# Reworked start-up and first image of the attention kernel: load order, weight folding, half-width normalisation, and a first softmax interleaved with the second score chunk

A Trainium2 kernel in raw Bass, reviewed for correctness before it was run.

## The reference

~~~python
import numpy as np
import jax
import jax.numpy as jnp
def _softmax(x, axis=-1):
    return jax.nn.softmax(x, axis=axis)
def _gelu(x):
    return jax.nn.gelu(x, approximate=True)
def _silu(x):
    return jax.nn.silu(x)
def _sigmoid(x):
    return jax.nn.sigmoid(x)
def _layernorm(x, axis=-1, eps=1e-5):
    m = jnp.mean(x, axis=axis, keepdims=True)
    v = jnp.var(x, axis=axis, keepdims=True)
    return (x - m) / jnp.sqrt(v + eps)
def _scatter_add(tgt, idx, src, axis=0):
    return tgt.at[idx].add(src)
def _segment_sum(src, seg, n):
    return jax.ops.segment_sum(src, seg, n)
kernel_name = 'mk_conv_preact_d1_conv_nhwc256_868303'
def setup_inputs(seed: int = 0):
    np.random.seed(seed)
    _w = jnp.asarray
    def _rec_inputs():
        import jax
        import jax.numpy as jnp
        _gk = jax.random.key(seed)
        x = 7.22e-05 + 1 * jax.random.normal(jax.random.fold_in(_gk, 1), (32, 32, 32, 256), jnp.float32)
        return x
    x = _rec_inputs()
    def _L0_conv_setup():
        import jax, jax.numpy as jnp
        import numpy as np
        C = 256
        key = jax.random.key(seed)
        ks = jax.random.split(key, 9)
        B, H, W = (32, 32, 32)
        s = C ** (-0.5)
        inputs = jax.random.normal(ks[0], (B, H, W, C), jnp.float32)
        Wq = jax.random.normal(ks[1], (C, C), jnp.float32) * s
        Wk = jax.random.normal(ks[2], (C, C), jnp.float32) * s
        Wv = jax.random.normal(ks[3], (C, C), jnp.float32) * s
        Wo = jax.random.normal(ks[4], (C, C), jnp.float32) * s
        bq = jnp.zeros((C,), jnp.float32)
        bk = jnp.zeros((C,), jnp.float32)
        bv = jnp.zeros((C,), jnp.float32)
        bo = jnp.zeros((C,), jnp.float32)
        return {'inputs': inputs, 'Wq': Wq, 'bq': bq, 'Wk': Wk, 'bk': bk, 'Wv': Wv, 'bv': bv, 'Wo': Wo, 'bo': bo}
    _L0_conv_all = _L0_conv_setup()
    _L0_conv_in = {k: v for k, v in _L0_conv_all.items() if k in ('Wq', 'bq', 'Wk', 'bk', 'Wv', 'bv', 'Wo', 'bo', )}
    del _L0_conv_all
    return {
        "x": x,
        "L0_conv_Wq": _L0_conv_in["Wq"],
        "L0_conv_bq": _L0_conv_in["bq"],
        "L0_conv_Wk": _L0_conv_in["Wk"],
        "L0_conv_bk": _L0_conv_in["bk"],
        "L0_conv_Wv": _L0_conv_in["Wv"],
        "L0_conv_bv": _L0_conv_in["bv"],
        "L0_conv_Wo": _L0_conv_in["Wo"],
        "L0_conv_bo": _L0_conv_in["bo"],
    }
def reference(x, L0_conv_Wq, L0_conv_bq, L0_conv_Wk, L0_conv_bk, L0_conv_Wv, L0_conv_bv, L0_conv_Wo, L0_conv_bo):
    import jax
    import jax.numpy as jnp
    def _L0_conv_ref(inputs, Wq, bq, Wk, bk, Wv, bv, Wo, bo):
        import jax, jax.numpy as jnp
        import numpy as np
        C = 256
        B, H, W, c = inputs.shape
        scale = jnp.float32(c) ** (-0.5)
        x = inputs.reshape(B, H * W, c)
        q = x @ Wq + bq
        k = x @ Wk + bk
        v = x @ Wv + bv
        scores = jnp.einsum('bnc,bmc->bnm', q, k) * scale
        attn = jax.nn.softmax(scores, axis=-1)
        attended = jnp.einsum('bnm,bmc->bnc', attn, v)
        out = attended @ Wo + bo
        return out.reshape(B, H, W, c)
    def _gn(v, G=32, eps=1e-5):
        B_, H_, W_, C_ = v.shape
        g = v.reshape(B_, H_, W_, G, C_ // G)
        m = jnp.mean(g, axis=(1, 2, 4), keepdims=True)
        s = jnp.var(g, axis=(1, 2, 4), keepdims=True)
        return ((g - m) / jnp.sqrt(s + eps)).reshape(v.shape)
    def _ln_c(v, eps=1e-6):
        m = jnp.mean(v, axis=-1, keepdims=True)
        s = jnp.var(v, axis=-1, keepdims=True)
        return (v - m) / jnp.sqrt(s + eps)
    def _ln_t(v, eps=1e-5):
        m = jnp.mean(v, axis=-1, keepdims=True)
        s = jnp.var(v, axis=-1, keepdims=True)
        return (v - m) / jnp.sqrt(s + eps)
    def _to_tokens(v):
        B_, H_, W_, C_ = v.shape
        return v.reshape(B_, H_ * W_, C_)
    def _from_tokens(t, like):
        return t.reshape(like.shape)
    x = x + _L0_conv_ref(_gn(x), L0_conv_Wq, L0_conv_bq, L0_conv_Wk, L0_conv_bk, L0_conv_Wv, L0_conv_bv, L0_conv_Wo, L0_conv_bo)
    return x
_drawn_inputs = setup_inputs
def setup_inputs(seed=0):
    import zlib
    import numpy as np
    out = dict(_drawn_inputs(seed))
    spreads = {'L0_conv_bq': (0.0, 0.8),
     'L0_conv_bk': (0.0, 0.8),
     'L0_conv_bv': (0.0, 0.1),
     'L0_conv_bo': (0.0, 0.1)}
    factors = {}
    for name, (base, spread) in spreads.items():
        noise = np.random.default_rng([zlib.crc32(name.encode()), seed]).standard_normal(out[name].shape)
        drawn = base * np.exp(spread * noise) if base else spread * noise
        out[name] = jnp.asarray(drawn.astype(out[name].dtype))
    for name, factor in factors.items():
        out[name] = (out[name] * factor).astype(out[name].dtype)
    return out
~~~

## The kernel before

This version passed the check below.

~~~python
from contextlib import ExitStack
import concourse.bass as bass
from concourse import mybir
F32 = mybir.dt.float32
F32R = mybir.dt.float32r
ALU = mybir.AluOpType
ACT = mybir.ActivationFunctionType
AX_X = mybir.AxisListType.X
P = 128
GROUPS = 32
EPS = 1e-5
def attention_kernel(nc, x, x_turned, wq, bq, wk, bk, wv, bv, wo, bo, out):
    B, H, W, C = x.shape
    N = H * W
    T = N // P
    K = C // P
    CH = 2
    Q = N // CH
    TQ = Q // P
    GC = C // GROUPS
    PIECE = 2
    NP = T // PIECE
    SQ = 32
    NQ = P // SQ
    NG = SQ // GC
    QB = Q // SQ
    SB = 4
    VC = C + 2
    SCALE = float(C) ** -0.5
    x_v = x.rearrange("b h w c -> b (h w) c").rearrange("b (p t) c -> b p t c", t=T)
    out_v = out.rearrange("b h w c -> b (h w) c").rearrange("b (p t) c -> b p t c", t=T)
    with ExitStack() as ctx:
        def sb(name, shape, dt=F32):
            return ctx.enter_context(nc.sbuf_tensor(name, shape, dt))
        def sem(name):
            return ctx.enter_context(nc.semaphore(name))
        def banks(name, n):
            return [ctx.enter_context(nc.psum_tensor(f"{name}{i}", [P, 512], F32)) for i in range(n)]
        ps_s = banks("ps_s", SB)
        ps_o = banks("ps_o", TQ)
        ps_g = [ps_o[0], ps_o[1], ps_s[2], ps_s[3]]
        ps_turn = [ps_o[0], ps_o[1], ps_s[2]]
        ps_a, ps_vo, ps_gb, ps_ob = ps_s[0], ps_s[1], ps_s[3], ps_o[3]
        ident = sb("ident", [P, P])
        ones = sb("ones", [P, P])
        minus_half = sb("minus_half", [P, NG])
        a_hi = sb("a_hi", [P, K, C], F32R)
        a_lo = sb("a_lo", [P, K, C], F32R)
        vo_hi = sb("vo_hi", [P, K, C], F32R)
        vo_lo = sb("vo_lo", [P, K, C], F32R)
        g_bias = sb("g_bias", [P, K])
        out_bias = sb("out_bias", [P, C])
        x_t = sb("x_t", [P, K, N])
        h_hi = sb("h_hi", [P, K, N], F32R)
        h_lo = sb("h_lo", [P, K, N], F32R)
        g_hi = sb("g_hi", [P, K, N], F32R)
        g_lo = sb("g_lo", [P, K, N], F32R)
        v_hi = sb("v_hi", [P, T, VC], F32R)
        v_lo = sb("v_lo", [P, T, C], F32R)
        bn_parts = sb("bn_parts", [P, K, 2, 6])
        chan = sb("chan", [P, 2, SQ])
        chan_turned = sb("chan_turned", [P, 2, SQ])
        mean_sum = sb("mean_sum", [P, NG])
        dev = sb("dev", [P, NG, GC])
        dev2 = sb("dev2", [P, NG, GC])
        spread = sb("spread", [P, NG, GC])
        var_sum = sb("var_sum", [P, NG])
        g_var = sb("g_var", [P, NG])
        group_stats = sb("group_stats", [P, 2, NG])
        norm = sb("norm", [P, 2, SQ])
        s_buf = [sb(f"s_buf{c}", [P, T, Q]) for c in range(CH)]
        p_hi = [sb(f"p_hi{c}", [P, T, Q], F32R) for c in range(CH)]
        p_lo = [sb(f"p_lo{c}", [P, T, Q], F32R) for c in range(CH)]
        top2 = sb("top2", [P, 2, Q])
        top_turned = sb("top_turned", [P, Q])
        part_max = sb("part_max", [P, QB])
        parts = sb("parts", [SQ, NQ, QB])
        query_max = sb("query_max", [P, QB])
        row_max = sb("row_max", [P, Q])
        rden = sb("rden", [P, T])
        o_buf = [sb(f"o_buf{c}", [P, TQ, C]) for c in range(CH)]
        raw = s_buf[1][:, 0:4, :].rearrange("p w (k n) -> p w k n", k=K)
        turned = s_buf[1][:, 4:7, :].rearrange("p w (k n) -> p w k n", k=K)
        tail = s_buf[1][:, 7, :]
        bq_col, bv_col = tail[:, 0:K], tail[:, K:2 * K]
        bo_row = tail[0:1, 8:8 + C]
        bv_wide = o_buf[1][:, 0, 0:K * P].rearrange("p (k n) -> p k n", k=K)
        wqk_in = sem("wqk_in")
        wvo_in = sem("wvo_in")
        const_step = sem("const_step")
        w_turned_ps = sem("w_turned_ps")
        w_turned = sem("w_turned")
        bv_ready = sem("bv_ready")
        fold_ps = sem("fold_ps")
        fold_hi = sem("fold_hi")
        fold_done = sem("fold_done")
        x_copied = [sem(f"x_copied{c}") for c in range(CH)]
        xt_landed = [sem(f"xt_landed{k}") for k in range(K)]
        bn_done = sem("bn_done")
        chan_done = sem("chan_done")
        chan_turned_done = sem("chan_turned_done")
        mean_step = sem("mean_step")
        spread_step = sem("spread_step")
        var_done = sem("var_done")
        rstd_done = sem("rstd_done")
        norm_done = sem("norm_done")
        h_done = sem("h_done")
        h_hi_done = sem("h_hi_done")
        h_lo_done = sem("h_lo_done")
        g_ps = sem("g_ps")
        g_hi_done = sem("g_hi_done")
        g_lo_done = sem("g_lo_done")
        v_ps = sem("v_ps")
        v_hi_done = sem("v_hi_done")
        v_lo_done = sem("v_lo_done")
        s_ps = sem("s_ps")
        s_out = sem("s_out")
        top_step = sem("top_step")
        top_turned_done = sem("top_turned_done")
        part_max_done = sem("part_max_done")
        parts_gathered = sem("parts_gathered")
        query_max_done = sem("query_max_done")
        row_max_done = sem("row_max_done")
        diff_done = sem("diff_done")
        p_hi_done = sem("p_hi_done")
        p_done = sem("p_done")
        p_lo_done = sem("p_lo_done")
        o_ps = sem("o_ps")
        rden_done = sem("rden_done")
        o_out = sem("o_out")
        stored = [sem(f"stored{c}") for c in range(CH)]
        block = ctx.enter_context(nc.Block())
        def after(eng, semaphore, value):
            if not isinstance(value, int) or value > 0:
                eng.wait_ge(semaphore, value)
        def nothing(*_):
            pass
        def images(eng, body):
            body(0, True, False)
            with eng.Fori(1, B - 1) as b:
                body(b, False, False)
            body(B - 1, False, True)
        @block.sync
        def _(sp):
            def load_turned(b):
                after(sp, h_lo_done, b * 2)
                for k in range(K):
                    sp.dma_start(x_t[:, k, :], x_turned[b, k * P:(k + 1) * P, :]).then_inc(xt_landed[k], 16)
            def residual(b, c):
                after(sp, x_copied[c], b * 16)
                sp.dma_start(out_v[b, :, c * TQ:(c + 1) * TQ, :],
                             x_v[b, :, c * TQ:(c + 1) * TQ, :]).then_inc(x_copied[c], 16)
            def load_weight(n, w, landed):
                sp.dma_start(raw[:, n, :, :], w.rearrange("(k p) n -> p k n", p=P)).then_inc(landed, 16)
            load_weight(0, wq, wqk_in)
            load_weight(1, wk, wqk_in)
            with nc.allow_non_contiguous_dma(reason="a short vector, once"):
                sp.dma_start(bq_col, bq.rearrange("(k p) -> p k", p=P)).then_inc(wqk_in, 16)
            load_turned(0)
            load_weight(2, wv, wvo_in)
            load_weight(3, wo, wvo_in)
            with nc.allow_non_contiguous_dma(reason="a short vector, once"):
                sp.dma_start(bv_col, bv.rearrange("(k p) -> p k", p=P)).then_inc(wvo_in, 16)
            sp.dma_start(bo_row, bo.rearrange("(a n) -> a n", a=1)).then_inc(wvo_in, 16)
            residual(0, 0)
            residual(0, 1)
            def body(b, first, last):
                if not last:
                    load_turned(b + 1)
                    residual(b + 1, 0)
                    residual(b + 1, 1)
            images(sp, body)
            after(sp, x_copied[0], 16 * B)
            after(sp, x_copied[1], 16 * B)
            after(sp, stored[0], 16 * B)
            after(sp, stored[1], 16 * B)
        @block.gpsimd
        def _(pool):
            pool.memset(ident[:], 0.0).then_inc(const_step, 1)
            pool.memset(chan[:], 0.0).then_inc(const_step, 1)
            pool.memset(ones[:], 1.0).then_inc(const_step, 1)
            pool.memset(minus_half[:], -0.5).then_inc(const_step, 1)
            pool.memset(v_hi[:, :, C:C + 1].bitcast(F32), 1.0).then_inc(const_step, 1)
            pool.memset(v_hi[:, :, C + 1:VC].bitcast(F32), 0.0).then_inc(const_step, 1)
            pool.wait_ge(const_step, 6)
            pool.affine_select(out=ident[:], in_=ident[:], compare_op=ALU.not_equal, fill=1.0, base=0,
                               pattern=[[-1, P]], channel_multiplier=1).then_inc(const_step, 1)
            def store(b, c):
                after(pool, x_copied[c], b * 16 + 16)
                after(pool, o_out, b * 8 + (4 * c + 4))
                pool.dma_start(out_v[b, :, c * TQ:(c + 1) * TQ, :], o_buf[c][:],
                               accum_op=ALU.add).then_inc(stored[c], 16)
            def inverse_std(b):
                pool.wait_ge(var_done, b + 1)
                pool.tensor_tensor(group_stats[:, 1, :], g_var[:], minus_half[:], ALU.pow).then_inc(rstd_done, 1)
            inverse_std(0)
            def body(b, first, last):
                if not first:
                    store(b - 1, 1)
                if not last:
                    inverse_std(b + 1)
                store(b, 0)
            images(pool, body)
            store(B - 1, 1)
        @block.scalar
        def _(act):
            def h_parts(b):
                after(act, s_ps, b * 16)
                for k in range(K):
                    act.wait_ge(h_done, b * 2 + (k + 1))
                    nc.scalar.activation(h_hi[:, k, :], x_t[:, k, :], ACT.Copy).then_inc(h_hi_done, 1)
            def g_part(b, i):
                act.wait_ge(g_ps, b * 4 + (i + 1))
                c, k = i // 2, i % 2
                nc.scalar.activation(g_hi[:, k, c * Q:(c + 1) * Q], ps_g[i][:], ACT.Identity,
                                     bias=g_bias[:, k:k + 1]).then_inc(g_hi_done, 1)
            def v_part(b, i):
                act.wait_ge(v_ps, b * 4 + (i + 1))
                nc.scalar.activation(v_hi[:, 2 * i:2 * i + 2, 0:C], ps_g[i][:].rearrange("p (t n) -> p t n", t=2),
                                     ACT.Copy).then_inc(v_hi_done, 1)
            def scores_out(b, c, m):
                after(act, p_lo_done, b * 8 + (4 * c + m // PIECE + 1 - 8))
                act.wait_ge(s_ps, b * 16 + (8 * c + m + 1))
                nc.scalar.activation(s_buf[c][:, m, :], ps_s[(8 * c + m) % SB][:], ACT.Copy).then_inc(s_out, 1)
            def exponentials_hi(b, c, i):
                rows = slice(i * PIECE, (i + 1) * PIECE)
                if i == 0:
                    after(act, o_ps, b * 8 + (4 * c + 4 - 8))
                act.wait_ge(diff_done, b * 8 + (4 * c + i + 1))
                nc.scalar.activation(p_hi[c][:, rows, :], s_buf[c][:, rows, :], ACT.Exp,
                                     scale=SCALE).then_inc(p_hi_done, 1)
            def exponentials(b, c, i):
                piece = s_buf[c][:, i * PIECE:(i + 1) * PIECE, :]
                nc.scalar.activation(piece, piece, ACT.Exp, scale=SCALE).then_inc(p_done, 1)
            act.wait_ge(fold_ps, 1)
            nc.scalar.activation(a_hi[:], ps_a[:].rearrange("p (k n) -> p k n", k=K), ACT.Copy).then_inc(fold_hi, 1)
            h_parts(0)
            act.wait_ge(fold_ps, 3)
            nc.scalar.activation(vo_hi[:], ps_vo[:].rearrange("p (k n) -> p k n", k=K), ACT.Copy).then_inc(fold_hi, 1)
            act.wait_ge(fold_done, 2)
            for i in range(4):
                g_part(0, i)
            def softmax_beside(b, c, project):
                for i in range(NP - 1):
                    exponentials_hi(b, c, i)
                    if i == 1:
                        project(2)
                    exponentials(b, c, i)
                    if i == 0:
                        project(0)
                        project(1)
                    elif i == 1:
                        project(3)
            def last_exponentials(b, c):
                exponentials_hi(b, c, NP - 1)
                exponentials(b, c, NP - 1)
            def body(b, first, last):
                scores_out(b, 0, 0)
                if not first:
                    last_exponentials(b - 1, 1)
                for m in range(1, T):
                    scores_out(b, 0, m)
                if first:
                    for i in range(4):
                        v_part(b, i)
                softmax_beside(b, 0, nothing if first else (lambda i: v_part(b, i)))
                scores_out(b, 1, 0)
                last_exponentials(b, 0)
                for m in range(1, T):
                    scores_out(b, 1, m)
                if not last:
                    h_parts(b + 1)
                softmax_beside(b, 1, nothing if last else (lambda i: g_part(b + 1, i)))
            images(act, body)
            last_exponentials(B - 1, 1)
        @block.vector
        def _(dve):
            def channel_stats(b):
                for i in range(4):
                    h, k = i // 2, i % 2
                    if h == 0:
                        dve.wait_ge(xt_landed[k], b * 16 + 16)
                    nc.vector.bn_stats(bn_parts[:, k, h, :], x_t[:, k, h * Q:(h + 1) * Q]).then_inc(bn_done, 1)
            def channel_sums(b):
                for k in range(K):
                    nc.vector.bn_aggr(chan[:, :, k], bn_parts[:, k, :, :]).then_inc(chan_done, 1)
            def by_group(buf):
                return buf[:].unsqueeze(2).broadcast_to([P, NG, GC])
            def group_means(b):
                dve.wait_ge(chan_done, b * 2 + 2)
                nc.vector.transpose(chan_turned[:].rearrange("p s c -> p (s c)"),
                                    chan[:].rearrange("p s c -> p (s c)")).then_inc(chan_turned_done, 1)
                dve.wait_ge(chan_turned_done, b + 1)
                nc.vector.tensor_reduce(mean_sum[:], chan_turned[:, 0, :].rearrange("p (g c) -> p g c", c=GC), AX_X,
                                        ALU.add).then_inc(mean_step, 1)
            def group_spread(b):
                dve.wait_ge(mean_step, b * 2 + 1)
                nc.vector.scalar_tensor_tensor(out=dev[:], in0=by_group(mean_sum), scalar=-1.0 / GC,
                                               in1=chan_turned[:, 0, :].rearrange("p (g c) -> p g c", c=GC),
                                               op0=ALU.mult, op1=ALU.add).then_inc(spread_step, 1)
                nc.vector.tensor_scalar(group_stats[:, 0, :], mean_sum[:], 1.0 / GC, None,
                                        ALU.mult).then_inc(mean_step, 1)
                dve.wait_ge(spread_step, b * 4 + 1)
                nc.vector.tensor_tensor(dev2[:], dev[:], dev[:], ALU.mult).then_inc(spread_step, 1)
                dve.wait_ge(spread_step, b * 4 + 2)
                nc.vector.tensor_tensor(spread[:], chan_turned[:, 1, :].rearrange("p (g c) -> p g c", c=GC), dev2[:],
                                        ALU.add).then_inc(spread_step, 1)
            def group_variance(b):
                dve.wait_ge(spread_step, b * 4 + 3)
                nc.vector.tensor_reduce(var_sum[:], spread[:], AX_X, ALU.add).then_inc(spread_step, 1)
                dve.wait_ge(spread_step, b * 4 + 4)
                nc.vector.tensor_scalar(g_var[:], var_sum[:], 1.0 / GC, EPS, ALU.mult, ALU.add).then_inc(var_done, 1)
            def turn_back(b):
                dve.wait_ge(mean_step, b * 2 + 2)
                dve.wait_ge(rstd_done, b + 1)
                nc.vector.transpose(norm[:].rearrange("p s (g c) -> p (s g) c", c=GC),
                                    group_stats[:].rearrange("p s g -> p (s g)").unsqueeze(2)
                                    .broadcast_to([P, 2 * NG, GC])).then_inc(norm_done, 1)
            def normalise(b):
                dve.wait_ge(norm_done, b + 1)
                for k in range(K):
                    nc.vector.tensor_scalar(x_t[:, k, :], x_t[:, k, :], norm[:, 0, k:k + 1], norm[:, 1, k:k + 1],
                                            ALU.subtract, ALU.mult).then_inc(h_done, 1)
            def h_rest(b, k):
                dve.wait_ge(h_hi_done, b * 2 + (k + 1))
                nc.vector.tensor_tensor(h_lo[:, k, :], x_t[:, k, :], h_hi[:, k, :].bitcast(F32),
                                        ALU.subtract).then_inc(h_lo_done, 1)
            def g_rest(b, i):
                c, k = i // 2, i % 2
                cols = slice(c * Q, (c + 1) * Q)
                dve.wait_ge(g_hi_done, b * 4 + (i + 1))
                nc.vector.scalar_tensor_tensor(out=g_lo[:, k, cols], in0=ps_g[i][:], scalar=g_bias[:, k:k + 1],
                                               in1=g_hi[:, k, cols].bitcast(F32), op0=ALU.add,
                                               op1=ALU.subtract).then_inc(g_lo_done, 1)
            def v_rest(b, i):
                dve.wait_ge(v_hi_done, b * 4 + (i + 1))
                nc.vector.tensor_tensor(v_lo[:, 2 * i:2 * i + 2, :], ps_g[i][:].rearrange("p (t n) -> p t n", t=2),
                                        v_hi[:, 2 * i:2 * i + 2, 0:C].bitcast(F32), ALU.subtract).then_inc(v_lo_done, 1)
            def maxima(b, c, step):
                s, top = s_buf[c], top2[:, 0, :]
                left, right, to, tiles = ((s[:, 0:2, :], s[:, 2:4, :], top2[:], 4),
                                          (top2[:], s[:, 4:6, :], top2[:], 6),
                                          (top, top2[:, 1, :], top, 6),
                                          (top, s[:, 6, :], top, 7),
                                          (top, s[:, 7, :], top, 8))[step]
                if step:
                    dve.wait_ge(top_step, b * 10 + (5 * c + step))
                dve.wait_ge(s_out, b * 16 + (8 * c + tiles))
                nc.vector.tensor_tensor(to, left, right, ALU.max).then_inc(top_step, 1)
            def part_maxima(b, c):
                dve.wait_ge(top_step, b * 10 + (5 * c + 5))
                nc.vector.transpose(top_turned[:], top2[:, 0, :]).then_inc(top_turned_done, 1)
                dve.wait_ge(top_turned_done, b * 2 + (c + 1))
                nc.vector.tensor_reduce(part_max[:], top_turned[:].rearrange("p (i k) -> p i k", k=SQ), AX_X,
                                        ALU.max).then_inc(part_max_done, 1)
            def query_maxima(b, c):
                dve.wait_ge(part_max_done, b * 2 + (c + 1))
                for a in range(NQ):
                    nc.vector.tensor_copy(parts[:, a, :], part_max[a * SQ:(a + 1) * SQ, :]).then_inc(parts_gathered, 1)
                dve.wait_ge(parts_gathered, (b * 2 + (c + 1)) * NQ)
                for a in range(NQ):
                    nc.vector.tensor_reduce(query_max[a * SQ:(a + 1) * SQ, :], parts[:].rearrange("p a i -> p i a"),
                                            AX_X, ALU.max).then_inc(query_max_done, 1)
            def row_maxima(b, c):
                dve.wait_ge(query_max_done, (b * 2 + (c + 1)) * NQ)
                nc.vector.transpose(row_max[:].rearrange("p (i k) -> p i k", k=SQ),
                                    query_max[:].unsqueeze(2).broadcast_to([P, QB, SQ])).then_inc(row_max_done, 1)
            def difference(b, c, i):
                piece = s_buf[c][:, i * PIECE:(i + 1) * PIECE, :]
                if i == 0:
                    dve.wait_ge(row_max_done, b * 2 + (c + 1))
                nc.vector.tensor_tensor(piece, piece, row_max[:].unsqueeze(1).broadcast_to([P, PIECE, Q]),
                                        ALU.subtract).then_inc(diff_done, 1)
            def p_rest(b, c, i):
                rows = slice(i * PIECE, (i + 1) * PIECE)
                if i == 0:
                    after(dve, o_ps, b * 8 + (4 * c + 4 - 8))
                dve.wait_ge(p_done, b * 8 + (4 * c + i + 1))
                nc.vector.tensor_tensor(p_lo[c][:, rows, :], s_buf[c][:, rows, :], p_hi[c][:, rows, :].bitcast(F32),
                                        ALU.subtract).then_inc(p_lo_done, 1)
            def finish(b, c, j):
                t = c * TQ + j
                dve.wait_ge(o_ps, b * 8 + (4 * c + j + 1))
                nc.vector.reciprocal(rden[:, t:t + 1], ps_o[j][:, C:C + 1]).then_inc(rden_done, 1)
                if j == 0:
                    dve.wait_ge(fold_done, 4)
                    after(dve, stored[c], b * 16)
                dve.wait_ge(rden_done, b * 8 + (4 * c + j + 1))
                nc.vector.scalar_tensor_tensor(out=o_buf[c][:, j, :], in0=ps_o[j][:, 0:C], scalar=rden[:, t:t + 1],
                                               in1=out_bias[:], op0=ALU.mult, op1=ALU.add).then_inc(o_out, 1)
            def turned_out(n):
                dve.wait_ge(w_turned_ps, n + 1)
                nc.vector.tensor_copy(turned[:, n, :, :],
                                      ps_turn[n][:].rearrange("p (k n) -> p k n", k=K)).then_inc(w_turned, 1)
            def fold_rest(n, hi, lo, ps):
                dve.wait_ge(fold_hi, n + 1)
                nc.vector.tensor_tensor(lo[:], ps[:].rearrange("p (k n) -> p k n", k=K),
                                        hi[:].bitcast(F32), ALU.subtract).then_inc(fold_done, 1)
            turned_out(0)
            turned_out(1)
            channel_stats(0)
            dve.wait_ge(const_step, 7)
            dve.wait_ge(bn_done, 4)
            channel_sums(0)
            fold_rest(0, a_hi, a_lo, ps_a)
            dve.wait_ge(fold_ps, 2)
            nc.vector.tensor_copy(g_bias[:], ps_gb[:, 0:K]).then_inc(fold_done, 1)
            group_means(0)
            group_spread(0)
            group_variance(0)
            turned_out(2)
            dve.wait_ge(wvo_in, 16 * 4)
            dve.wait_ge(const_step, 7)
            for j in range(K):
                nc.vector.tensor_scalar(bv_wide[:, j, :], ones[:], bv_col[:, j:j + 1], None, ALU.mult).then_inc(bv_ready, 1)
            turn_back(0)
            normalise(0)
            for k in range(K):
                h_rest(0, k)
            fold_rest(1, vo_hi, vo_lo, ps_vo)
            dve.wait_ge(fold_ps, 4)
            nc.vector.tensor_copy(out_bias[:], ps_ob[:, 0:C]).then_inc(fold_done, 1)
            for i in range(4):
                g_rest(0, i)
            def softmax_beside(b, c, finish_tile, h_next, project, next_stats, next_sums):
                part_maxima(b, c)
                finish_tile(0)
                query_maxima(b, c)
                finish_tile(1)
                row_maxima(b, c)
                h_next(0)
                h_next(1)
                difference(b, c, 0)
                difference(b, c, 1)
                finish_tile(2)
                difference(b, c, 2)
                next_stats()
                project(0)
                next_sums()
                finish_tile(3)
                project(1)
                p_rest(b, c, 0)
                project(2)
                difference(b, c, 3)
                project(3)
                p_rest(b, c, 1)
                p_rest(b, c, 2)
                p_rest(b, c, 3)
            def body(b, first, last):
                def next_stats():
                    channel_stats(b + 1)
                    dve.wait_ge(bn_done, b * 4 + 8)
                for step in range(5):
                    maxima(b, 0, step)
                if first:
                    next_stats()
                    for i in range(4):
                        v_rest(b, i)
                    channel_sums(b + 1)
                    softmax_beside(b, 0, nothing, nothing, nothing, nothing, nothing)
                elif last:
                    softmax_beside(b, 0, lambda j: finish(b - 1, 1, j), nothing, lambda i: v_rest(b, i),
                                   nothing, nothing)
                else:
                    softmax_beside(b, 0, lambda j: finish(b - 1, 1, j), nothing, lambda i: v_rest(b, i),
                                   next_stats, lambda: channel_sums(b + 1))
                if not last:
                    group_means(b + 1)
                    group_spread(b + 1)
                maxima(b, 1, 0)
                if not last:
                    group_variance(b + 1)
                maxima(b, 1, 1)
                if not last:
                    turn_back(b + 1)
                maxima(b, 1, 2)
                if not last:
                    normalise(b + 1)
                maxima(b, 1, 3)
                maxima(b, 1, 4)
                softmax_beside(b, 1, lambda j: finish(b, 0, j), nothing if last else (lambda k: h_rest(b + 1, k)),
                               nothing if last else (lambda i: g_rest(b + 1, i)), nothing, nothing)
            images(dve, body)
            for j in range(TQ):
                finish(B - 1, 1, j)
        @block.tensor
        def _(pe):
            def product(ps, pairs, sem_done, start=True, stop=True):
                for n, (stationary, moving) in enumerate(pairs):
                    last = nc.tensor.matmul(ps, stationary, moving, start=start and n == 0,
                                            stop=stop and n == len(pairs) - 1)
                if sem_done is not None:
                    last.then_inc(sem_done, 1)
            wq_t, wk_t, wv_t = (turned[:, n, :, :] for n in range(3))
            wo_sb = raw[:, 3, :, :]
            def turn_weight(n):
                for j in range(K):
                    for k in range(K):
                        last = nc.tensor.transpose(ps_turn[n][:, j * C + k * P:j * C + (k + 1) * P],
                                                   raw[:, n, k, j * P:(j + 1) * P], ident[:])
                last.then_inc(w_turned_ps, 1)
            def fold(ps, left_t, right):
                for k in range(K):
                    product(ps[:, k * C:(k + 1) * C],
                            [(left_t[:, j, k * P:(k + 1) * P], right[:, j, :]) for j in range(K)],
                            fold_ps if k == K - 1 else None)
            def project_g(b):
                pe.wait_ge(h_hi_done, b * 2 + 2)
                pe.wait_ge(h_lo_done, b * 2 + 2)
                for i in range(4):
                    c, k = i // 2, i % 2
                    if i < 2:
                        after(pe, o_out, b * 8 + (i + 1 - 8))
                    elif i == 2:
                        after(pe, s_out, b * 16)
                    rows, cols = slice(k * P, (k + 1) * P), slice(c * Q, (c + 1) * Q)
                    product(ps_g[i][:], [(a[:, kk, rows], h[:, kk, cols]) for kk in range(K)
                                             for a, h in ((a_hi, h_hi), (a_hi, h_lo), (a_lo, h_hi))], g_ps)
            def project_v(b):
                for i in range(4):
                    if i < 2:
                        after(pe, o_out, b * 8 + (i + 1 - 4))
                    elif i == 2:
                        pe.wait_ge(s_out, b * 16 + 8)
                    for tt in range(2):
                        cols = slice((2 * i + tt) * P, (2 * i + tt + 1) * P)
                        product(ps_g[i][:, tt * C:(tt + 1) * C],
                                [(h[:, kk, cols], w[:, kk, :]) for kk in range(K)
                                 for h, w in ((h_hi, vo_hi), (h_hi, vo_lo), (h_lo, vo_hi))],
                                v_ps if tt == 1 else None)
            def scores(b, c, m):
                if m == 0:
                    pe.wait_ge(g_lo_done, b * 4 + (2 * c + 2))
                if m in (2, 3):
                    pe.wait_ge(v_lo_done if c else g_lo_done, b * 4 + (m + 1))
                after(pe, s_out, b * 16 + (8 * c + m + 1 - SB))
                rows, cols = slice(m * P, (m + 1) * P), slice(c * Q, (c + 1) * Q)
                product(ps_s[(8 * c + m) % SB][:], [(h[:, kk, rows], g[:, kk, cols]) for kk in range(K)
                                                    for h, g in ((h_hi, g_hi), (h_hi, g_lo), (h_lo, g_hi))], s_ps)
            def attend(b, c, j):
                if j == 0:
                    pe.wait_ge(v_lo_done, b * 4 + 4)
                if j >= 2:
                    after(pe, o_out, b * 8 + (4 * c + j + 1 - 4))
                ps, cols = ps_o[j], slice(j * P, (j + 1) * P)
                for m in range(T):
                    if j == 0 and m % PIECE == 0:
                        pe.wait_ge(p_lo_done, b * 8 + (4 * c + m // PIECE + 1))
                    nc.tensor.matmul(ps[:, 0:VC], p_hi[c][:, m, cols], v_hi[:, m, :], start=m == 0, stop=False)
                    nc.tensor.matmul(ps[:, 0:C], p_hi[c][:, m, cols], v_lo[:, m, :], start=False, stop=False)
                    last = nc.tensor.matmul(ps[:, 0:VC], p_lo[c][:, m, cols], v_hi[:, m, :], start=False,
                                            stop=m == T - 1)
                last.then_inc(o_ps, 1)
            pe.wait_ge(wqk_in, 16 * 3)
            pe.wait_ge(const_step, 7)
            turn_weight(0)
            turn_weight(1)
            pe.wait_ge(w_turned, 2)
            fold(ps_a, wq_t, wk_t)
            for k in range(K):
                product(ps_gb[:, k:k + 1], [(wk_t[:, j, k * P:(k + 1) * P], bq_col[:, j:j + 1]) for j in range(K)],
                        fold_ps if k == K - 1 else None)
            pe.wait_ge(wvo_in, 16 * 4)
            turn_weight(2)
            pe.wait_ge(w_turned, 3)
            fold(ps_vo, wv_t, wo_sb)
            pe.wait_ge(bv_ready, K)
            product(ps_ob[:, 0:C], [(bv_wide[:, j, :], wo_sb[:, j, :]) for j in range(K)]
                    + [(ones[0:1, :], bo_row)], fold_ps)
            pe.wait_ge(fold_done, 2)
            project_g(0)
            pe.wait_ge(fold_done, 4)
            def body(b, first, last):
                for m in range(T):
                    scores(b, 0, m)
                if not first:
                    for j in range(TQ):
                        attend(b - 1, 1, j)
                project_v(b)
                for m in range(T):
                    scores(b, 1, m)
                for j in range(TQ):
                    attend(b, 0, j)
                if not last:
                    project_g(b + 1)
            images(pe, body)
            for j in range(TQ):
                attend(B - 1, 1, j)
_INS = ['x'] + [f'L0_conv_{n}' for n in ('Wq', 'bq', 'Wk', 'bk', 'Wv', 'bv', 'Wo', 'bo')]
_OUTS = [((32, 32, 32, 256), 'float32')]
def kernel(**inputs):
    import numpy as _np
    import concourse.bacc as _bacc
    from concourse import mybir as _mybir
    from concourse.bass_utils import run_bass_kernel_spmd as _run
    nc = _bacc.Bacc("TRN2", target_bir_lowering=False, num_devices=1)
    arrays, args = {}, []
    for name in _INS:
        a = _np.ascontiguousarray(inputs[name])
        arrays[f"in_{name}_dram"] = a
        args.append(nc.dram_tensor(f"in_{name}_dram", a.shape, _mybir.dt.from_np(a.dtype), kind="ExternalInput").ap())
    for i, (shape, dtype) in enumerate(_OUTS):
        dt = _mybir.dt.from_np(_np.dtype(dtype))
        args.append(nc.dram_tensor(f"out_{i}_dram", shape, dt, kind="ExternalOutput").ap())
    B, H, W, C = arrays["in_x_dram"].shape
    x_turned = arrays["in_x_dram"].reshape(B, P, H * W // P, C).transpose(0, 3, 2, 1).reshape(B, C, H * W)
    arrays["in_x_turned_dram"] = _np.ascontiguousarray(x_turned)
    turned = nc.dram_tensor("in_x_turned_dram", x_turned.shape, _mybir.dt.float32, kind="ExternalInput").ap()
    attention_kernel(nc, args[0], turned, *args[1:])
    r = _run(nc, [arrays], core_ids=[0])
    got = tuple(r.results[0][f"out_{i}_dram"] for i in range(len(_OUTS)))
    return got[0]
~~~

## The change

The change shortens the time before the first scores. The turned input loads first, weight transposes are evacuated on the scalar engine, and image 0 is normalised and split in column halves so that the first projection can start on half of it. The value/output fold moves behind the first eight score tiles, in a bank of its own. Image 1's statistics and normalisation move to the start of image 0's vector work, and image 0's first softmax is interleaved with the score copies of its second chunk.

~~~diff
--- before.py
+++ after.py
@@ -39,9 +39,9 @@
         ps_s = banks("ps_s", SB)
         ps_o = banks("ps_o", TQ)
         ps_g = [ps_o[0], ps_o[1], ps_s[2], ps_s[3]]
         ps_turn = [ps_o[0], ps_o[1], ps_s[2]]
-        ps_a, ps_vo, ps_gb, ps_ob = ps_s[0], ps_s[1], ps_s[3], ps_o[3]
+        ps_a, ps_vo, ps_gb, ps_ob = ps_s[0], ps_o[2], ps_s[3], ps_o[3]
         ident = sb("ident", [P, P])
         ones = sb("ones", [P, P])
         minus_half = sb("minus_half", [P, NG])
         a_hi = sb("a_hi", [P, K, C], F32R)
@@ -85,8 +85,10 @@
         bq_col, bv_col = tail[:, 0:K], tail[:, K:2 * K]
         bo_row = tail[0:1, 8:8 + C]
         bv_wide = o_buf[1][:, 0, 0:K * P].rearrange("p (k n) -> p k n", k=K)
         wqk_in = sem("wqk_in")
+        bq_in = sem("bq_in")
+        bias_in = sem("bias_in")
         wvo_in = sem("wvo_in")
         const_step = sem("const_step")
         w_turned_ps = sem("w_turned_ps")
         w_turned = sem("w_turned")
@@ -103,8 +105,11 @@
         spread_step = sem("spread_step")
         var_done = sem("var_done")
         rstd_done = sem("rstd_done")
         norm_done = sem("norm_done")
+        first_h = sem("first_h")
+        first_h_hi = sem("first_h_hi")
+        first_h_lo = sem("first_h_lo")
         h_done = sem("h_done")
         h_hi_done = sem("h_hi_done")
         h_lo_done = sem("h_lo_done")
         g_ps = sem("g_ps")
@@ -151,18 +156,17 @@
                 sp.dma_start(out_v[b, :, c * TQ:(c + 1) * TQ, :],
                              x_v[b, :, c * TQ:(c + 1) * TQ, :]).then_inc(x_copied[c], 16)
             def load_weight(n, w, landed):
                 sp.dma_start(raw[:, n, :, :], w.rearrange("(k p) n -> p k n", p=P)).then_inc(landed, 16)
+            load_turned(0)
             load_weight(0, wq, wqk_in)
             load_weight(1, wk, wqk_in)
-            with nc.allow_non_contiguous_dma(reason="a short vector, once"):
-                sp.dma_start(bq_col, bq.rearrange("(k p) -> p k", p=P)).then_inc(wqk_in, 16)
-            load_turned(0)
             load_weight(2, wv, wvo_in)
             load_weight(3, wo, wvo_in)
-            with nc.allow_non_contiguous_dma(reason="a short vector, once"):
-                sp.dma_start(bv_col, bv.rearrange("(k p) -> p k", p=P)).then_inc(wvo_in, 16)
-            sp.dma_start(bo_row, bo.rearrange("(a n) -> a n", a=1)).then_inc(wvo_in, 16)
+            with nc.allow_non_contiguous_dma(reason="two short vectors, once"):
+                sp.dma_start(bq_col, bq.rearrange("(k p) -> p k", p=P)).then_inc(bq_in, 16)
+                sp.dma_start(bv_col, bv.rearrange("(k p) -> p k", p=P)).then_inc(bias_in, 16)
+            sp.dma_start(bo_row, bo.rearrange("(a n) -> a n", a=1)).then_inc(bias_in, 16)
             residual(0, 0)
             residual(0, 1)
             def body(b, first, last):
                 if not last:
@@ -204,12 +208,16 @@
             store(B - 1, 1)
         @block.scalar
         def _(act):
             def h_parts(b):
-                after(act, s_ps, b * 16)
+                act.wait_ge(s_ps, b * 16)
                 for k in range(K):
                     act.wait_ge(h_done, b * 2 + (k + 1))
                     nc.scalar.activation(h_hi[:, k, :], x_t[:, k, :], ACT.Copy).then_inc(h_hi_done, 1)
+            def first_h_part(k, c, ready, done):
+                act.wait_ge(ready, k + 1)
+                cols = slice(c * Q, (c + 1) * Q)
+                nc.scalar.activation(h_hi[:, k, cols], x_t[:, k, cols], ACT.Copy).then_inc(done, 1)
             def g_part(b, i):
                 act.wait_ge(g_ps, b * 4 + (i + 1))
                 c, k = i // 2, i % 2
                 nc.scalar.activation(g_hi[:, k, c * Q:(c + 1) * Q], ps_g[i][:], ACT.Identity,
@@ -231,13 +239,23 @@
                                      scale=SCALE).then_inc(p_hi_done, 1)
             def exponentials(b, c, i):
                 piece = s_buf[c][:, i * PIECE:(i + 1) * PIECE, :]
                 nc.scalar.activation(piece, piece, ACT.Exp, scale=SCALE).then_inc(p_done, 1)
-            act.wait_ge(fold_ps, 1)
-            nc.scalar.activation(a_hi[:], ps_a[:].rearrange("p (k n) -> p k n", k=K), ACT.Copy).then_inc(fold_hi, 1)
-            h_parts(0)
-            act.wait_ge(fold_ps, 3)
-            nc.scalar.activation(vo_hi[:], ps_vo[:].rearrange("p (k n) -> p k n", k=K), ACT.Copy).then_inc(fold_hi, 1)
+            def turned_out(n):
+                act.wait_ge(w_turned_ps, n + 1)
+                nc.scalar.activation(turned[:, n, :, :], ps_turn[n][:].rearrange("p (k n) -> p k n", k=K),
+                                     ACT.Copy).then_inc(w_turned, 1)
+            def fold_first(hi, ps, value):
+                act.wait_ge(fold_ps, value)
+                nc.scalar.activation(hi[:], ps[:].rearrange("p (k n) -> p k n", k=K), ACT.Copy).then_inc(fold_hi, 1)
+            turned_out(0)
+            turned_out(1)
+            turned_out(2)
+            first_h_part(0, 0, first_h, first_h_hi)
+            first_h_part(1, 0, first_h, first_h_hi)
+            fold_first(a_hi, ps_a, 1)
+            first_h_part(0, 1, h_done, h_hi_done)
+            first_h_part(1, 1, h_done, h_hi_done)
             act.wait_ge(fold_done, 2)
             for i in range(4):
                 g_part(0, i)
             def softmax_beside(b, c, project):
@@ -253,22 +271,39 @@
                         project(3)
             def last_exponentials(b, c):
                 exponentials_hi(b, c, NP - 1)
                 exponentials(b, c, NP - 1)
+            def first_softmax():
+                fold_first(vo_hi, ps_vo, 3)
+                for i in range(4):
+                    v_part(0, i)
+                exponentials_hi(0, 0, 0)
+                scores_out(0, 1, 0)
+                exponentials(0, 0, 0)
+                scores_out(0, 1, 1)
+                exponentials_hi(0, 0, 1)
+                scores_out(0, 1, 2)
+                exponentials(0, 0, 1)
+                scores_out(0, 1, 3)
+                for i in (2, 3):
+                    exponentials_hi(0, 0, i)
+                    exponentials(0, 0, i)
+                for m in range(4, T):
+                    scores_out(0, 1, m)
             def body(b, first, last):
                 scores_out(b, 0, 0)
                 if not first:
                     last_exponentials(b - 1, 1)
                 for m in range(1, T):
                     scores_out(b, 0, m)
                 if first:
-                    for i in range(4):
-                        v_part(b, i)
-                softmax_beside(b, 0, nothing if first else (lambda i: v_part(b, i)))
-                scores_out(b, 1, 0)
-                last_exponentials(b, 0)
-                for m in range(1, T):
-                    scores_out(b, 1, m)
+                    first_softmax()
+                else:
+                    softmax_beside(b, 0, lambda i: v_part(b, i))
+                    scores_out(b, 1, 0)
+                    last_exponentials(b, 0)
+                    for m in range(1, T):
+                        scores_out(b, 1, m)
                 if not last:
                     h_parts(b + 1)
                 softmax_beside(b, 1, nothing if last else (lambda i: g_part(b + 1, i)))
             images(act, body)
@@ -320,8 +355,17 @@
                 dve.wait_ge(norm_done, b + 1)
                 for k in range(K):
                     nc.vector.tensor_scalar(x_t[:, k, :], x_t[:, k, :], norm[:, 0, k:k + 1], norm[:, 1, k:k + 1],
                                             ALU.subtract, ALU.mult).then_inc(h_done, 1)
+            def first_normalise(k, c, done):
+                cols = slice(c * Q, (c + 1) * Q)
+                nc.vector.tensor_scalar(x_t[:, k, cols], x_t[:, k, cols], norm[:, 0, k:k + 1], norm[:, 1, k:k + 1],
+                                        ALU.subtract, ALU.mult).then_inc(done, 1)
+            def first_h_rest(k, c, ready, done):
+                cols = slice(c * Q, (c + 1) * Q)
+                dve.wait_ge(ready, k + 1)
+                nc.vector.tensor_tensor(h_lo[:, k, cols], x_t[:, k, cols], h_hi[:, k, cols].bitcast(F32),
+                                        ALU.subtract).then_inc(done, 1)
             def h_rest(b, k):
                 dve.wait_ge(h_hi_done, b * 2 + (k + 1))
                 nc.vector.tensor_tensor(h_lo[:, k, :], x_t[:, k, :], h_hi[:, k, :].bitcast(F32),
                                         ALU.subtract).then_inc(h_lo_done, 1)
@@ -387,42 +431,68 @@
                     after(dve, stored[c], b * 16)
                 dve.wait_ge(rden_done, b * 8 + (4 * c + j + 1))
                 nc.vector.scalar_tensor_tensor(out=o_buf[c][:, j, :], in0=ps_o[j][:, 0:C], scalar=rden[:, t:t + 1],
                                                in1=out_bias[:], op0=ALU.mult, op1=ALU.add).then_inc(o_out, 1)
-            def turned_out(n):
-                dve.wait_ge(w_turned_ps, n + 1)
-                nc.vector.tensor_copy(turned[:, n, :, :],
-                                      ps_turn[n][:].rearrange("p (k n) -> p k n", k=K)).then_inc(w_turned, 1)
             def fold_rest(n, hi, lo, ps):
                 dve.wait_ge(fold_hi, n + 1)
                 nc.vector.tensor_tensor(lo[:], ps[:].rearrange("p (k n) -> p k n", k=K),
                                         hi[:].bitcast(F32), ALU.subtract).then_inc(fold_done, 1)
-            turned_out(0)
-            turned_out(1)
             channel_stats(0)
             dve.wait_ge(const_step, 7)
             dve.wait_ge(bn_done, 4)
             channel_sums(0)
-            fold_rest(0, a_hi, a_lo, ps_a)
-            dve.wait_ge(fold_ps, 2)
-            nc.vector.tensor_copy(g_bias[:], ps_gb[:, 0:K]).then_inc(fold_done, 1)
             group_means(0)
             group_spread(0)
             group_variance(0)
-            turned_out(2)
-            dve.wait_ge(wvo_in, 16 * 4)
-            dve.wait_ge(const_step, 7)
+            turn_back(0)
+            dve.wait_ge(norm_done, 1)
+            first_normalise(0, 0, first_h)
+            first_normalise(1, 0, first_h)
+            first_normalise(0, 1, h_done)
+            first_normalise(1, 1, h_done)
+            first_h_rest(0, 0, first_h_hi, first_h_lo)
+            first_h_rest(1, 0, first_h_hi, first_h_lo)
+            fold_rest(0, a_hi, a_lo, ps_a)
+            first_h_rest(0, 1, h_hi_done, h_lo_done)
+            first_h_rest(1, 1, h_hi_done, h_lo_done)
+            dve.wait_ge(fold_ps, 2)
+            nc.vector.tensor_copy(g_bias[:], ps_gb[:, 0:K]).then_inc(fold_done, 1)
+            for i in range(4):
+                g_rest(0, i)
+            dve.wait_ge(bias_in, 16 * 2)
             for j in range(K):
                 nc.vector.tensor_scalar(bv_wide[:, j, :], ones[:], bv_col[:, j:j + 1], None, ALU.mult).then_inc(bv_ready, 1)
-            turn_back(0)
-            normalise(0)
-            for k in range(K):
-                h_rest(0, k)
-            fold_rest(1, vo_hi, vo_lo, ps_vo)
-            dve.wait_ge(fold_ps, 4)
-            nc.vector.tensor_copy(out_bias[:], ps_ob[:, 0:C]).then_inc(fold_done, 1)
-            for i in range(4):
-                g_rest(0, i)
+            def second_stats():
+                channel_stats(1)
+                dve.wait_ge(bn_done, 8)
+                channel_sums(1)
+                group_means(1)
+                group_spread(1)
+                maxima(0, 0, 0)
+                group_variance(1)
+                maxima(0, 0, 1)
+                turn_back(1)
+                maxima(0, 0, 2)
+                normalise(1)
+                maxima(0, 0, 3)
+                maxima(0, 0, 4)
+            def first_softmax():
+                part_maxima(0, 0)
+                query_maxima(0, 0)
+                row_maxima(0, 0)
+                fold_rest(1, vo_hi, vo_lo, ps_vo)
+                dve.wait_ge(fold_ps, 4)
+                nc.vector.tensor_copy(out_bias[:], ps_ob[:, 0:C]).then_inc(fold_done, 1)
+                difference(0, 0, 0)
+                for i in range(4):
+                    v_rest(0, i)
+                difference(0, 0, 1)
+                p_rest(0, 0, 0)
+                difference(0, 0, 2)
+                p_rest(0, 0, 1)
+                difference(0, 0, 3)
+                p_rest(0, 0, 2)
+                p_rest(0, 0, 3)
             def softmax_beside(b, c, finish_tile, h_next, project, next_stats, next_sums):
                 part_maxima(b, c)
                 finish_tile(0)
                 query_maxima(b, c)
@@ -449,33 +519,31 @@
             def body(b, first, last):
                 def next_stats():
                     channel_stats(b + 1)
                     dve.wait_ge(bn_done, b * 4 + 8)
-                for step in range(5):
-                    maxima(b, 0, step)
                 if first:
-                    next_stats()
-                    for i in range(4):
-                        v_rest(b, i)
-                    channel_sums(b + 1)
-                    softmax_beside(b, 0, nothing, nothing, nothing, nothing, nothing)
-                elif last:
+                    second_stats()
+                    first_softmax()
+                else:
+                    for step in range(5):
+                        maxima(b, 0, step)
+                if last:
                     softmax_beside(b, 0, lambda j: finish(b - 1, 1, j), nothing, lambda i: v_rest(b, i),
                                    nothing, nothing)
-                else:
+                elif not first:
                     softmax_beside(b, 0, lambda j: finish(b - 1, 1, j), nothing, lambda i: v_rest(b, i),
                                    next_stats, lambda: channel_sums(b + 1))
-                if not last:
+                if not first and not last:
                     group_means(b + 1)
                     group_spread(b + 1)
                 maxima(b, 1, 0)
-                if not last:
+                if not first and not last:
                     group_variance(b + 1)
                 maxima(b, 1, 1)
-                if not last:
+                if not first and not last:
                     turn_back(b + 1)
                 maxima(b, 1, 2)
-                if not last:
+                if not first and not last:
                     normalise(b + 1)
                 maxima(b, 1, 3)
                 maxima(b, 1, 4)
                 softmax_beside(b, 1, lambda j: finish(b, 0, j), nothing if last else (lambda k: h_rest(b + 1, k)),
@@ -503,13 +571,20 @@
                 for k in range(K):
                     product(ps[:, k * C:(k + 1) * C],
                             [(left_t[:, j, k * P:(k + 1) * P], right[:, j, :]) for j in range(K)],
                             fold_ps if k == K - 1 else None)
-            def project_g(b):
-                pe.wait_ge(h_hi_done, b * 2 + 2)
-                pe.wait_ge(h_lo_done, b * 2 + 2)
+            def project_g(b, first=False):
+                if first:
+                    pe.wait_ge(first_h_hi, 2)
+                    pe.wait_ge(first_h_lo, 2)
+                else:
+                    pe.wait_ge(h_hi_done, b * 2 + 2)
+                    pe.wait_ge(h_lo_done, b * 2 + 2)
                 for i in range(4):
                     c, k = i // 2, i % 2
+                    if first and i == 2:
+                        pe.wait_ge(h_hi_done, 2)
+                        pe.wait_ge(h_lo_done, 2)
                     if i < 2:
                         after(pe, o_out, b * 8 + (i + 1 - 8))
                     elif i == 2:
                         after(pe, s_out, b * 16)
@@ -550,36 +625,42 @@
                     nc.tensor.matmul(ps[:, 0:C], p_hi[c][:, m, cols], v_lo[:, m, :], start=False, stop=False)
                     last = nc.tensor.matmul(ps[:, 0:VC], p_lo[c][:, m, cols], v_hi[:, m, :], start=False,
                                             stop=m == T - 1)
                 last.then_inc(o_ps, 1)
-            pe.wait_ge(wqk_in, 16 * 3)
+            pe.wait_ge(wqk_in, 16 * 2)
             pe.wait_ge(const_step, 7)
             turn_weight(0)
             turn_weight(1)
+            pe.wait_ge(wvo_in, 16 * 2)
+            turn_weight(2)
             pe.wait_ge(w_turned, 2)
             fold(ps_a, wq_t, wk_t)
+            pe.wait_ge(bq_in, 16)
             for k in range(K):
                 product(ps_gb[:, k:k + 1], [(wk_t[:, j, k * P:(k + 1) * P], bq_col[:, j:j + 1]) for j in range(K)],
                         fold_ps if k == K - 1 else None)
-            pe.wait_ge(wvo_in, 16 * 4)
-            turn_weight(2)
             pe.wait_ge(w_turned, 3)
-            fold(ps_vo, wv_t, wo_sb)
-            pe.wait_ge(bv_ready, K)
-            product(ps_ob[:, 0:C], [(bv_wide[:, j, :], wo_sb[:, j, :]) for j in range(K)]
-                    + [(ones[0:1, :], bo_row)], fold_ps)
             pe.wait_ge(fold_done, 2)
-            project_g(0)
-            pe.wait_ge(fold_done, 4)
+            project_g(0, True)
+            def second_fold():
+                fold(ps_vo, wv_t, wo_sb)
+                pe.wait_ge(bv_ready, K)
+                product(ps_ob[:, 0:C], [(bv_wide[:, j, :], wo_sb[:, j, :]) for j in range(K)]
+                        + [(ones[0:1, :], bo_row)], fold_ps)
+                pe.wait_ge(fold_done, 3)
             def body(b, first, last):
                 for m in range(T):
                     scores(b, 0, m)
-                if not first:
+                if first:
+                    second_fold()
+                else:
                     for j in range(TQ):
                         attend(b - 1, 1, j)
                 project_v(b)
                 for m in range(T):
                     scores(b, 1, m)
+                if first:
+                    pe.wait_ge(fold_done, 4)
                 for j in range(TQ):
                     attend(b, 0, j)
                 if not last:
                     project_g(b + 1)
~~~

## The check

The check is the build for the chip, then a run in the instruction-level simulator with its race detector on. The run must end, and the outputs must be finite and agree with the reference within bounds. The ways it can end:

A. it passes
B. a data race: two accesses to the same memory (SBUF, PSUM or DRAM) that nothing orders, a PSUM bank conflict among them
C. a semaphore race: a wait that different increments can meet, or an increment or clear that is not ordered with a wait and can change what the wait sees
D. deadlock or hang: instructions wait on each other for ever, whether the build finds the cycle, the simulator stops, or the run times out
E. NaN or inf turns up in an output or on the way
F. wrong values: finite, but they differ from the reference by more than the check allows
G. a read of memory that was never written or still holds another tile's data, or an access out of bounds
H. the build refuses the kernel: no space, an operand or instruction that the hardware rules do not allow, or a check of the builder such as low-precision accumulation
I. the chip stops the program with an error

## The review, before the run

**Weights aliased onto `s_buf[1]` (riskiest).** `second_fold` now reads `wv_t`, `wo_sb` and `bo_row` after the first scores, and all three lie in `s_buf[1]`. The first overwrite is `scores_out(0,1,0)`, which waits for `s_ps` 9. PE issues that score after `second_fold` and `project_v(0)`, so PE order covers every PE read. DVE's read of `bv_col` reaches the same point through `bv_ready`. `bv_wide` in `o_buf[1]` is next written by `finish(0,1,0)`, behind `o_ps` 5. Safe.

**PSUM banks.**
- `ps_vo` is now `ps_o[2]`, unused until `second_fold`. ACT reads it after `fold_ps` 3, DVE after `fold_hi` 2. `attend(0,0,2)` comes after `pe.wait_ge(fold_done, 4)`.
- `ps_ob` is `ps_o[3]`. DVE's copy makes `fold_done` 4, before any attend.
- `ps_a` (`ps_s[0]`) and `ps_gb` (`ps_s[3]`) are released by `fold_done` 2, before `project_g(0, True)`.
- The `ps_turn` banks are released by `w_turned` 3, which PE waits for before `project_g`.
- `project_v(0)` reuses `ps_o[0]` and `ps_o[1]`. `g_lo_done` 4 was already waited for in `scores(0,0,3)`. `ps_s[2]` and `ps_s[3]` wait for `s_out` 8.

**Halves of `x_t` and `h`.** `first_h`, `first_h_hi` and `first_h_lo` each reach 2. `h_done`, `h_hi_done` and `h_lo_done` also reach 2 for image 0, so the later `b * 2` formulas hold. Tiles i=0,1 of `project_g` use only columns of c=0; i=2 waits for the second halves. `load_turned(1)` waits only for `h_lo_done` 2, so the first-half reads rely on DVE order. The earlier version relies on the same property on ACT: nobody waits for `p_hi_done`, yet `p_hi` is read after `p_done`. Accepted there, so sound here.

**DMA semaphores.** `wqk_in` 32, `wvo_in` 32, `bq_in` 16 and `bias_in` 32 are each waited for at their full totals. PE inherits `bo_row` through `bias_in`, DVE, `bv_ready`.

**Image 1 statistics.** In `second_stats`, `bn_done` reaches 8, `chan_done` 4, `mean_step` 4, `var_done` 2 and `h_done` 4. The later group calls are guarded by `not first and not last`, so nothing runs twice. Pool runs `inverse_std(1)` before `store(0,0)`, so `rstd_done` 2 arrives without a store. `norm`, `g_var` and `group_stats` are rewritten only after image 0's readers.

**Deadlock in the first softmax (least trust).**
- DVE reaches `fold_rest(1)` needing `fold_hi` 2. ACT supplies it after `scores_out(0,0,7)` and `fold_ps` 3. PE's `bv_ready` 2 was raised before DVE entered the body.
- PE waits for `fold_done` 3, then `project_v`. ACT `v_part` and DVE `v_rest` need nothing from the exponentials.
- ACT `scores_out(0,1,2)` needs `s_ps` 11; PE there needs `v_lo_done` 3. DVE runs all four `v_rest` after `difference(0,0,0)`, so it arrives.
- Scores m=4..7 need `s_out` 9..12, raised by the four interleaved copies.
- DVE `p_rest(0,0,1)` needs `p_done` 2, which ACT raises before `exponentials_hi(0,0,2)`; that needs `diff_done` 3, issued just before `p_rest(0,0,1)`. `difference(0,0,3)` precedes `p_rest(0,0,2)`. No cycle.
- Totals for chunk (0,0): `diff_done`, `p_done` and `p_lo_done` 4 each, `top_step` 5, `s_out` 8. Those are the values the Fori body assumes.

**`h_parts`.** It is now called only for b+1. `act.wait_ge(s_ps, b * 16)` protects image 0's `h_hi`, last read by `scores(0,1,7)`.

**Shapes, dtypes, numerics.** The ACT copy into `turned` is fp32 to fp32, with the view DVE used. Half slices with `.bitcast(F32)` follow `g_hi[:, k, cols].bitcast(F32)`. The arithmetic is unchanged. `ps_vo` is written over all 512 columns before it is read. About 52 semaphores are used, below the 256 on the core, of which some are reserved.

Chances: A 91%, B 3%, C 1%, D 2%, E 0.5%, F 1%, G 0.5%, H 0.8%, I 0.2%.

Forecast: A.

## The result

The version passed the check. It also gave the right result on a Trainium2 chip.

## An earlier try

An earlier version of this change failed with a semaphore race:

~~~text
SemaphoreRace: PE (I-1248) waits for semaphore $102 wvo_in >= 32, which can be met by SP (I-56) (incremented it to 16), SP (I-57) (incremented it to 32) and also by SP (I-59) (incremented it to 48), SP (I-60) (incremented it to 64): on hardware the wait may pass after either.
~~~

From that version to this one:

~~~diff
--- before.py
+++ after.py
@@ -87,6 +87,7 @@
         bv_wide = o_buf[1][:, 0, 0:K * P].rearrange("p (k n) -> p k n", k=K)
         wqk_in = sem("wqk_in")
         bq_in = sem("bq_in")
+        bias_in = sem("bias_in")
         wvo_in = sem("wvo_in")
         const_step = sem("const_step")
         w_turned_ps = sem("w_turned_ps")
@@ -163,8 +164,8 @@
             load_weight(3, wo, wvo_in)
             with nc.allow_non_contiguous_dma(reason="two short vectors, once"):
                 sp.dma_start(bq_col, bq.rearrange("(k p) -> p k", p=P)).then_inc(bq_in, 16)
-                sp.dma_start(bv_col, bv.rearrange("(k p) -> p k", p=P)).then_inc(wvo_in, 16)
-            sp.dma_start(bo_row, bo.rearrange("(a n) -> a n", a=1)).then_inc(wvo_in, 16)
+                sp.dma_start(bv_col, bv.rearrange("(k p) -> p k", p=P)).then_inc(bias_in, 16)
+            sp.dma_start(bo_row, bo.rearrange("(a n) -> a n", a=1)).then_inc(bias_in, 16)
             residual(0, 0)
             residual(0, 1)
             def body(b, first, last):
@@ -457,7 +458,7 @@
             nc.vector.tensor_copy(g_bias[:], ps_gb[:, 0:K]).then_inc(fold_done, 1)
             for i in range(4):
                 g_rest(0, i)
-            dve.wait_ge(wvo_in, 16 * 4)
+            dve.wait_ge(bias_in, 16 * 2)
             for j in range(K):
                 nc.vector.tensor_scalar(bv_wide[:, j, :], ones[:], bv_col[:, j:j + 1], None, ALU.mult).then_inc(bv_ready, 1)
             def second_stats():
~~~

## Why

The one place settled by a run is the weight DMA semaphore. In the earlier try, four DMAs raised `wvo_in`: the `wv` and `wo` loads, then the `bv` and `bo` vectors. PE waited for only half of the total, with `pe.wait_ge(wvo_in, 16 * 2)`. SP holds none of the four back behind another, so nothing decided which two DMAs would supply the 32. The tool named SP I-56 and I-57 against I-59 and I-60.

The Trainium skill ("DMA: Bandwidth & Descriptors") explains why this matters. Each transfer's engines raise the semaphore independently, so only a transfer's full increment shows that its data has landed. The version before the change waited for `16 * 4`, the full total. The earlier try, in moving `turn_weight(2)` forward, lowered PE's wait to half of that total.

The passing version sends both vectors to `bias_in`. `wvo_in` then totals 32 and PE waits for 32. `bias_in` totals 32 and DVE waits with `dve.wait_ge(bias_in, 16 * 2)`. PE has no wait on `bias_in`, yet it reads `bo_row`. The link is DVE, which raises `bv_ready` after that wait, and `pe.wait_ge(bv_ready, K)`.

No run tested the other places one by one. The code orders them as follows.

- **The fold's bank.** `second_fold` follows `scores(0, 0, 7)`, whose wait shows only `s_out` 0 + 7 + 1 - 4 = 4. With `ps_vo` left on `ps_s[1]`, the fold would overwrite score tile 5 with no proof that ACT had copied it: a data race (not run). `ps_o[2]` has no earlier use. `attend(0, 0, 2)` writes it only after `pe.wait_ge(fold_done, 4)`, and `fold_done` 3 already marks both of its reads as done.

- **Weights inside `s_buf[1]`.** The parts of `raw`, `turned` and `tail` that `second_fold` reads must survive until it ends. The first overwrite of `s_buf[1]`, `scores_out(0, 1, 0)`, waits for `s_ps` 9. PE issues that score after `second_fold` and `project_v(0)`. Running the fold after the second chunk's scores would lose this order (not run).

- **Column halves.** `project_g(0, True)` waits for `first_h_hi` and `first_h_lo`, and again at `i == 2`. The wait before it, `pe.wait_ge(fold_done, 2)`, is stronger. DVE raises `fold_done` to 2 with the `g_bias` copy, which comes after all four `first_h_rest` calls. Thus, as far as DVE completes in order, `project_g` starts after both halves of `h_lo` anyway. The half waits then add no order of their own (not run without them), and the split does not yet let PE start on half of it.

- **Counts carried into the loop.** Image 0's second halves raise `h_done`, `h_hi_done` and `h_lo_done` to 2, and the first halves use semaphores of their own. Raising `h_hi_done` for all four halves would leave 4 where the loop's `b * 2` terms expect 2 (not run).

- **Progress in the first softmax.** ACT waits in `exponentials_hi(0, 0, 0)` for `diff_done` 1, which DVE raises before its `v_rest` calls. Those need `v_hi_done` 1 to 4, and ACT's four `v_part` calls stand before that wait. PE waits in `scores(0, 1, 2)` for `v_lo_done` 3, which `v_rest` supplies. ACT's `scores_out(0, 1, 2)` stands after `exponentials_hi(0, 0, 1)`, whose difference DVE issues after all four `v_rest`. The run ended, so these waits form no cycle.

`load_turned(1)` waits only for `h_lo_done` 2, so the first-half reads of `x_t` depend on DVE completing in order. The pass shows that the detector accepts this. It does not isolate it.

## On a chip

The simulator's check passed and the version also gave the right result on a Trainium2 chip, but how many chip runs there were is not shown. A chip result cannot by itself prove timing-dependent orders; the tool message about the earlier try says that on hardware such a wait "may pass after either". That image 0's first-half reads are covered by a later DVE increment rests on the code and the passing check.

## The review in hindsight

The forecast of A was right. The step that the earlier try bears out is "`wqk_in` 32, `wvo_in` 32, `bq_in` 16 and `bias_in` 32 are each waited for at their full totals", together with the note that PE gets `bo_row` through `bias_in`, DVE and `bv_ready`. That comparison of totals with waits is exactly what separates the passing version from the failed one.

One point can be added. Under the halves, the review rightly says "i=2 waits for the second halves", but an earlier wait covers them too. `pe.wait_ge(fold_done, 2)` stands before `project_g(0, True)`, and DVE raises that 2 only after `first_h_rest(1, 1, h_hi_done, h_lo_done)`. As far as DVE completes in order, the stronger wait already covers what the half waits cover; no run was made without them. This does not affect the forecast.

The review put least trust in the first softmax's deadlock, and its count of that place holds.

## What to carry to other kernels

When a change moves a consumer earlier, check whether its DMA wait has become partial. If several unordered DMAs raise one semaphore, a wait below their total can be met by the wrong ones; give each group that is waited for separately its own semaphore, as `bias_in` does here, and wait for the full total. The Trainium skill's DMA page states the same for transfers in flight together: only a transfer's full increment shows that its data has landed. Then trace who still orders a reader that has no wait of its own, as `bv_ready` does for `bo_row`.
